# A change to a kernel

A Trainium2 kernel in raw Bass. Each change is traced through the code before it is run; then its result is given, and at the end why.

## The inputs

From the reference program:

~~~python
kernel_name = 'mk_decoder_postln_d2_seqx_r4_91c077'
~~~

The reference program's inputs, by name, type and shape:

~~~text
x: float32 [8, 256, 512]
ctx_2048: float32 [8, 256, 512]
mask_BxSxS2_ff0: float32 [8, 256, 256]
L0_attn_Wq: float32 [512, 2048]
L0_attn_Wk: float32 [512, 1024]
L0_attn_Wv: float32 [512, 1024]
L0_attn_Wg: float32 [512, 8]
L0_attn_Wc: float32 [2048, 512]
L0_attn_bc: float32 [512]
L0_ffn_w_router: float32 [512, 128]
L0_ffn_w_gate: float32 [512, 2048]
L0_ffn_w_up: float32 [512, 2048]
L0_ffn_w_down: float32 [256, 512]
L0_ffn_amplitudes: float32 [128, 8, 2]
L0_ffn_expert_scale: float32 [128]
L0_ffn_shared_w_gate: float32 [512, 512]
L0_ffn_shared_w_up: float32 [512, 512]
L0_ffn_shared_w_down: float32 [512, 512]
L1_attn_Wq: float32 [512, 512]
L1_attn_Wk: float32 [128, 512]
L1_attn_Wv: float32 [128, 512]
L1_attn_memory: float32 [128, 128]
L1_attn_memory_norm: float32 [128, 1]
L1_attn_memory_weight: float32 [1]
L1_xattn_wq: float32 [512, 512]
L1_xattn_bq: float32 [512]
L1_xattn_wk: float32 [512, 512]
L1_xattn_bk: float32 [512]
L1_xattn_wv: float32 [512, 512]
L1_xattn_bv: float32 [512]
L1_xattn_wo: float32 [512, 512]
L1_xattn_bo: float32 [512]
L1_ffn_router_w: float32 [8, 512]
L1_ffn_down_w: float32 [8, 16, 512]
L1_ffn_up_w: float32 [8, 512, 16]
~~~

## The kernel

This version passes the check below. Parts that the changes do not touch are left out, as marked.

~~~python
from contextlib import ExitStack
import numpy as np
import concourse.bass as bass
from concourse import mybir
F32 = mybir.dt.float32
F32R = mybir.dt.float32r
BF16 = mybir.dt.bfloat16
I32 = mybir.dt.int32
ALU = mybir.AluOpType
ACTF = mybir.ActivationFunctionType
AX = mybir.AxisListType
NT = 16
# ... lines 13 to 18 left out
        self.sem, self.base, self.by = sem, base, by
# ... lines 20 to 47 left out
class Kit:
# ... lines 49 to 65 left out
    def flag(self, name, n, by=1):
        f = Flag(self.sem(name), self.told.get(name, 0), by)
# ... lines 68 to 113 left out
        self.K, self.tiles, self.by_act, self.after = K, list(tiles), by_act, after
# ... lines 115 to 233 left out
    before = [0] + [NT + 8 * k for k in range(6)]
# ... lines 235 to 1073 left out
def experts0(K, apart):
# ... lines 1075 to 1108 left out
        base, q = 80 * (p // 2), p % 2
# ... lines 1110 to 1148 left out
    def banks():
        for tick in range(first, last):
# ... lines 1151 to 1153 left out
            if tick < 159:
                for v in out_at.get(tick, ()):
                    R.use(("e_out", v), 1, o_add.upto(v + 1), among=among)
            for v in flip_at.get(tick, ()):
                R.use(("e_flip", v), 1, u_lo.upto(v + 1), among=among)
            if tick >= 159:
                for v in out_at.get(tick, ()):
# ... lines 1161 to 1174 left out
    def tensor(e):
# ... lines 1176 to 1264 left out
        for tick in range(first, last):
# ... lines 1266 to 1270 left out
            if tick < 159:
                for v in out_at.get(tick, ()):
                    out(v)
            for v in flip_at.get(tick, ()):
                flip(v)
            if tick >= 159:
                for v in out_at.get(tick, ()):
# ... lines 1278 to 1289 left out
    def scalar(e):
        for tick in range(first, last):
# ... lines 1292 to 1319 left out
            for v in flip_at.get(tick, ()):
# ... lines 1321 to 1354 left out
    def vector(e):
# ... lines 1356 to 1404 left out
        def add_out(tick):
            for v in out_at.get(tick, ()):
# ... lines 1407 to 1411 left out
        for tick in range(first, last):
# ... lines 1413 to 1423 left out
            for v in flip_at.get(tick, ()):
# ... lines 1425 to 1489 left out
                last_.then_inc(w_lo.sem, 1)
            if tick in down_at:
                k, c = down_at[tick], (2, 4, 0)[down_at[tick]]
                e.wait_ge(*d_hi.upto(k + 1))
                for a in (0, 1):
                    last_ = e.tensor_tensor(DL[:, c + a, :], dst[:, a, :], DH[:, c + a, :].bitcast(F32), ALU.subtract)
                last_.then_inc(d_lo.sem, 1)
            yield
    def sync(e):
        def fetch(w):
            k = w % 10
            if k < 2:
                for a, name in enumerate(("sgate", "sup")):
                    e.dma_start(sg[:, :, 256 * a:256 * a + 256], d[name][:, :, 256 * k:256 * k + 256]).then_inc(in_w.sem, 16)
            else:
                e.dma_start(sg[:, :, :], d["gu"][k - 2]).then_inc(in_w.sem, 16)
        def down(k):
            c = (2, 4, 0)[k]
            e.dma_start(dst[:, :, :], d["wd"][:, c:c + 2, :]).then_inc(in_d.sem, 16)
        for tick in range(first, last):
            if tick == first:
                for x in second_half:
                    e.wait_ge(*x)
                e.dma_start(dst[:, :, :].rearrange("p a c -> p (a c)")[:, 0:512].rearrange("p (k c) -> p k c", k=KC),
                            d["wr"]).then_inc(in_r.sem, 16)
                fetch(0)
            if tick == -4:
                e.wait_ge(*r_hi.upto(1))
                e.wait_ge(*r_lo.upto(1))
                down(0)
                e.wait_ge(*w_lo.upto(1))
                fetch(1)
            if tick == -2:
                for x in old:
                    e.wait_ge(*x)
                e.dma_start(am[:, :, :], d["amp"]).then_inc(in_am.sem, 16)
                e.dma_start(es[:, :], d["es"].rearrange("(n a) -> n a", a=1)).then_inc(in_am.sem, 16)
            if tick in down_at and down_at[tick] < 2:
                e.wait_ge(*d_lo.upto(down_at[tick] + 1))
                down(down_at[tick] + 1)
            if tick >= 0 and tick in split_at and split_at[tick] < 19:
                e.wait_ge(*w_lo.upto(split_at[tick] + 1))
                fetch(split_at[tick] + 1)
            yield
    K.late, K.loadable, K.past_tiles, K.last_split = norms[2:], K.cross_ends, last, max(split_at) + 1
    K.early = (*K.cross_ends, w_lo.upto(20), d_lo.upto(3), r_mm.upto(4), t_mm.upto(152))
    K.ends = (o_mm.upto(48), u_hi.upto(48), o_add.upto(48), t_add.upto(112), w_lo.upto(20), d_lo.upto(3), t_mul.upto(U), *K.cross_ends)
    return Stage(last - first, banks, tensor, scalar, vector, gpsimd, sync)
def attention1(K):
    nc, d, PS, xN, idF = K.nc, K.d, K.PS, K.xN, K.idF
    J, B = 16, 8
    ends, came, late, loadable, early = K.ends, list(K.tx), K.late, K.loadable, K.early
    W = Places(K, 0)
    WH, WL = W("aWH", [128, KC, 768], F32R), W("aWL", [128, KC, 768], F32R)
    wst = K.nc.alloc_sbuf_tensor_at("awst", [128, KC, 768], F32, offset=W.at)
    XH, XL = [], []
    for i in range(2):
        XH.append(W(f"aXH{i}", [128, KC, 256], F32R))
        XL.append(W(f"aXL{i}", [128, KC, 256], F32R))
    QH = [W(f"aQH{i}", [128, 2, 256], F32R) for i in range(2)]
    QL = [W(f"aQL{i}", [128, 2, 256], F32R) for i in range(2)]
    KH, KL, vT = W("aKH", [128, 256], F32R), W("aKL", [128, 256], F32R), W("avT", [128, 256])
    qr = [W(f"aqr{i}", [128, 2, 256]) for i in range(2)]
    e1, sgm = [W("ae0", [128, 2, 256])], [W("sgm0", [128, 2, 256])]
    qs, ks = [W("aqs0", [128, 4, 2, 256], F32R)], [W("aks0", [128, 4, 256], F32R)]
    V = [W("aV0", [128, 2, 8, 32])]
    mw, w1, w0 = W("amw", [128, 1]), W("aw1", [128, 1]), W("aw0", [128, 1])
    mem = W("mem", [128, 130])
    M = [W(f"aM{i}", [128, 2, 16]) for i in range(2)]
    rc, rm = W("arc", [128, 2, 16, 1]), W("arm", [128, 2, 2, 1])
    assert W.at <= K.floor + 44160 + 32768
    qs += [W(f"aqs{i}", [128, 4, 2, 256], F32R) for i in (1, 2, 3)]
    e1.append(W("ae1", [128, 2, 256]))
    sgm.append(W("sgm1", [128, 2, 256]))
    PT = W("aPT", [128, 8, 2, 512])
    ks += [W(f"aks{i}", [128, 4, 256], F32R) for i in (1, 2)]
    V += [W(f"aV{i}", [128, 2, 8, 32]) for i in (1, 2)]
    nT = W("anT", [128, 2, 512])
    mh, ml = W("amh", [16, 256], F32R), W("aml", [16, 256], F32R)
    oN, am = W("aoN", [128, 2, 2, 8, 16]), W("aam", [128, 2, 2, 128])
# ... lines 1570 to 1581 stand in the diff
        put(base - 4, 4, "rows", j)
        for g in (0, 1):
            put(base + 4 * g + 5, 3, "pv", j, g)
        for lag, what in ((11, "fin"), (14, "n1"), (15, "n2"), (16, "n3"), (17, "n4")):
            put(base + lag, 7, what, j)
    put(-27, 7, "gate", 0)
    for i in range(10):
        put(8 * J - 28 + 2 * i, 8, "next_load", 0, i)
    for i in (0, 1):
        put(8 * J - 14 + 4 * i, 8, "next_split", 0, i)
    for p in (0, 1):
        for i in range(4):
            if p:
                put(10 + i, 7, "late_tile", p, i)
            put(5 + 12 * p + i, 7, "late_apply", p, i)
        put(3 + 12 * p, 7, "late_stats", p)
        put(4 + 12 * p, 7, "late_root", p)
    for n in range(11):
        put(-34 + n // 2, 5, "split", 0, n)
    first, alone, last = min(at), -17, max(at) + 1
    plan = [(slot, [what for _, _, what in sorted(at.get(slot, ()), key=lambda x: x[:2])]) for slot in range(first, last)]
    in_w, in_mem, in_mw = K.dma("dma_w"), K.dma("dma_mem", 3), K.dma("dma_mem_weight")
    in_k = [K.dma("dma_stack_k%d" % y, 6 * (3 - y // 2)) for y in range(3)]
    in_q = [K.dma("dma_stack_q%d" % z, 24) for z in range(4)]
    r_in = K.dma("dma_rows_in", 4 * J)
    w_hi, w_lo = K.flag("act_w_hi", 11), K.flag("pool_w_lo", 11)
    g_exp, g_out = K.flag("act_gate", 1), K.flag("dve_gates", 3)
    cleared, ones = K.flag("pool_cleared", 6), K.flag("pool_ones", 3)
    x_mm, x_hi, x_lo = K.flag("pe_turned", B), K.flag("act_x_hi", B), K.flag("dve_x_lo", B)
    k_mm, k_hi, k_lo = K.flag("pe_keys", B), K.flag("act_k_hi", B), K.flag("dve_k_lo", B)
    u_mm, v_in = K.flag("pe_project", B), K.flag("dve_values", B)
    v_mm, v_out = K.flag("pe_values", B), K.flag("act_values", B)
    q_mm, q_raw, q_hi, q_lo = (K.flag("pe_qk", 2 * J), K.flag("act_q", 2 * J), K.flag("act_q_hi", 2 * J),
                               K.flag("pool_q_lo", J))
    l_min, l_max, l_exp, l_out = K.flag("pool_min", J), K.flag("pool_max", J), K.flag("act_elu", J), K.flag("pool_elu", J)
    e_mm, e_out = K.flag("pe_memory", J), K.flag("dve_memory", J)
    s_mm, s_max = K.flag("pe_scores", 8 * J), K.flag("dve_max", 8 * J)
    m_mm, m_hi, m_lo = K.flag("pe_max_turned", J), K.flag("act_max_hi", J), K.flag("dve_max_lo", J)
    t_mm, t_exp = K.flag("pe_scores_turned", 8 * J), K.flag("act_exp", 8 * J)
    p_mm, p_out = K.flag("pe_attended", 2 * J), K.flag("act_attended", 2 * J)
    f_mm, f_out = K.flag("pe_fin", J), K.flag("dve_quotient", J)
    added = K.flag("pool_added", 4 * J)
    blocks = [(4, 0), (4, 1), (5, None)] + [(m, h) for m in range(4) for h in (0, 1)]
    nth, of_tile, n_added = {}, {}, 0
    R, rooms = K.rooms, K.rooms.of
    norms = {}
    for what, j, i in (step for _, slot in plan for step in slot):
        bt = j // 2
        if what in ("fin", "memory"):
            for q in (0, 1):
                n_added += 1
                nth[what, j, q] = n_added, of_tile.get(2 * bt + q)
                of_tile[2 * bt + q] = n_added
                K.tx[2 * bt + q] = (added.upto(n_added),)
        elif what == "n1" and j % 2 and j < 15:
            norms[j] = Norm(K, (j - 1, j), False)
    norms[15] = Norm(K, (14, 15), True)
    def banks():
        for _, slot in plan:
            for what, j, i in slot:
                bt = j // 2
                if what == "turn_hi":
                    R.take(("a_turn", bt), 2)
                elif what == "turn_lo":
                    R.give(("a_turn", bt), 2, x_lo.upto(bt + 1))
                elif what == "key":
                    R.use(("a_key", bt), 1, k_lo.upto(bt + 1))
                elif what == "value":
                    R.use(("a_value", bt), 1, v_in.upto(bt + 1))
                elif what == "query":
                    R.use(("a_query", j, i), 1, q_hi.upto(2 * j + i + 1))
                elif what == "value_turn":
                    R.use(("a_value_turn", bt), 1, v_out.upto(bt + 1))
                elif what == "scores":
                    R.use(("a_s", j, i), 2, s_max.upto(8 * j + i + 1))
                elif what == "rows":
                    R.use(("a_m", j), 1, m_lo.upto(j + 1), pack=True)
                elif what == "turned":
                    R.use(("a_t", j, i), 2, t_exp.upto(8 * j + i + 1))
                elif what == "pv":
                    R.use(("a_pv", j, i), 1, p_out.upto(2 * j + i + 1), pack=True)
                elif what in ("fin", "memory"):
# ... lines 1664 to 1673 left out
    def tensor(e):
# ... lines 1675 to 1680 left out
        for at_slot, slot in plan:
            if at_slot in (-28, alone):
                for w in early if at_slot == -28 else ends:
                    e.wait_ge(*w)
            for what, j, i in slot:
# ... lines 1686 to 1709 left out
                elif what == "query":
# ... lines 1711 to 1723 left out
                elif what == "memory":
# ... lines 1725 to 1791 left out
    def scalar(e):
        for w in loadable:
            e.wait_ge(*w)
        for at_slot, slot in plan:
            if at_slot in (-28, alone):
                for w in early if at_slot == -28 else ends:
                    e.wait_ge(*w)
            for what, j, i in slot:
# ... lines 1800 to 1820 left out
                elif what == "query":
# ... lines 1822 to 1866 left out
    def vector(e):
        step = K.steps(e, "dve_step")
        for at_slot, slot in plan:
            if at_slot in (-28, alone):
                for w in early if at_slot == -28 else ends:
                    e.wait_ge(*w)
            for what, j, i in slot:
# ... lines 1874 to 1881 left out
                elif what == "gate":
                    e.wait_ge(*g_exp.upto(1))
                    step(e.tensor_scalar(w1[:, :], w1[:, :], 1.0, None, ALU.add))
                    e.reciprocal(w1[:, :], w1[:, :]).then_inc(g_out.sem, 1)
                    e.wait_ge(*g_out.upto(1))
                    e.tensor_scalar(w0[:, :], w1[:, :], -1.0, 1.0, ALU.mult, ALU.add).then_inc(g_out.sem, 1)
                    e.wait_ge(*in_mem.upto(3))
                    e.tensor_scalar(mem[:, 0:128], mem[:, 0:128], w1[:, 0:1], None, ALU.mult).then_inc(g_out.sem, 1)
                elif what == "late_tile":
                    late[j].early(e, step, i, i + 1)
                elif what == "late_stats":
                    late[j].stats(e, step, 4)
                    late[j].seed(e, step)
                elif what == "late_root":
                    late[j].newton(e, step)
                    late[j].hand_over(e)
                elif what == "key":
                    b = rooms["a_key", bt][0]
                    if bt:
                        e.wait_ge(*in_k[(bt - 1) % 3].upto(6 * ((bt - 1) // 3 + 1)))
                    e.wait_ge(*k_hi.upto(bt + 1))
                    e.tensor_tensor(KL[:, :], PS[:, b, 0:256], KH[:, :].bitcast(F32), ALU.subtract).then_inc(k_lo.sem, 1)
                elif what == "value":
                    if bt:
                        e.wait_ge(*v_mm.upto(bt))
                    e.wait_ge(*u_mm.upto(bt + 1))
                    e.tensor_copy(vT[:, :], PS[:, rooms["a_value", bt][0], 0:256]).then_inc(v_in.sem, 1)
                elif what == "memory":
                    b = rooms["a_memory", j][0]
                    if j:
                        e.wait_ge(*added.upto(nth["memory", j - 1, 1][0]))
                    e.wait_ge(*e_mm.upto(j + 1))
                    v = PS[:, b:b + 2, :].rearrange("p q (a c) -> p q a c", a=2)
                    step(e.reciprocal(rm[:, :, :, :], v[:, :, :, 128:129]))
                    e.tensor_tensor(am[:, :, :, :], v[:, :, :, 0:128], rm[:, :, :, :].broadcast_to([128, 2, 2, 128]),
                                    ALU.mult).then_inc(e_out.sem, 1)
                elif what == "scores":
                    b = rooms["a_s", j, i][0]
                    if j >= 2 and i == 0:
                        e.wait_ge(*m_mm.upto(j - 1))
                    e.wait_ge(*s_mm.upto(8 * j + i + 1))
                    e.tensor_reduce(M[j % 2][:, :, :].rearrange("x q (h c) -> x h q c", h=2)[:, :, :, i],
                                    PS[:, b:b + 2, :].rearrange("p h (q k) -> p h q k", q=2), AX.X,
                                    ALU.max).then_inc(s_max.sem, 1)
                elif what == "rows":
                    b = rooms["a_m", j][0]
                    e.wait_ge(*m_hi.upto(j + 1))
                    if j:
                        e.wait_ge(*r_in.upto(4 * j))
                    e.scalar_tensor_tensor(out=ml[:, :], in0=PS[0:16, b, 0:256], scalar=-1.0, in1=mh[:, :].bitcast(F32),
                                           op0=ALU.mult, op1=ALU.subtract).then_inc(m_lo.sem, 1)
                elif what == "fin":
                    b = rooms["a_fin", j][0]
                    if j:
                        e.wait_ge(*added.upto(nth["fin", j - 1, 1][0]))
                    e.wait_ge(*f_mm.upto(j + 1))
                    v = PS[:, b:b + 2, :].rearrange("p q (h c) -> p q h c", c=32)
                    step(e.reciprocal(rc[:, :, :, :], v[:, :, :, 16:17]))
                    e.tensor_tensor(oN[:, :, :, :, :].rearrange("p q a h c -> p q (a h) c"), v[:, :, :, 0:16],
                                    rc[:, :, :, :].broadcast_to([128, 2, 16, 16]), ALU.mult).then_inc(f_out.sem, 1)
                elif j in norms and j < 15:
                    if what == "n1":
                        norms[j].stats(e, step)
                    elif what == "n2":
                        norms[j].seed(e, step)
                    elif what == "n3":
                        norms[j].newton(e, step)
                    elif what == "n4":
                        norms[j].apply_dve(e)
            yield
    def gpsimd(e):
        for w in loadable:
            e.wait_ge(*w)
        def clear(y):
            e.memset(ks[y][:, :, :].bitcast(F32), 1.0).then_inc(ones.sem, 1)
            e.memset(V[y][:, :, :, 16:32], 0.0).then_inc(cleared.sem, 1)
            e.wait_ge(*cleared.upto(2 * y + 1))
            e.memset(V[y][:, :, :, 16:17], 1.0).then_inc(cleared.sem, 1)
            e.wait_ge(*cleared.upto(2 * y + 2))
        for at_slot, slot in plan:
# ... lines 1962 to 1969 stand in the diff
                    m, h = blocks[i]
                    e.wait_ge(*w_hi.upto(i + 1))
                    e.tensor_tensor(part(WL, m, h), source(m, h), part(WH, m, h).bitcast(F32),
                                    ALU.subtract).then_inc(w_lo.sem, 1)
                elif what == "query" and i:
                    if j >= 2:
                        e.wait_ge(*in_q[(j - 2) % 4].upto(6 * ((j - 2) // 4 + 1)))
                    e.wait_ge(*q_raw.upto(2 * j + 2))
                    e.wait_ge(*q_hi.upto(2 * j + 2))
                    e.tensor_tensor(QL[j % 2][:, :, :], qr[j % 2][:, :, :], QH[j % 2][:, :, :].bitcast(F32),
                                    ALU.subtract).then_inc(q_lo.sem, 1)
                    e.wait_ge(*q_lo.upto(j + 1))
                    e.tensor_scalar(e1[j % 2][:, :, :], qr[j % 2][:, :, :], 0.0, None, ALU.min).then_inc(l_min.sem, 1)
                    e.wait_ge(*l_min.upto(j + 1))
                    e.tensor_scalar(qr[j % 2][:, :, :], qr[j % 2][:, :, :], 0.0, -1.0, ALU.max, ALU.add).then_inc(l_max.sem, 1)
                elif what == "next_split":
                    if i == 0:
                        for w in (*(f.upto(24) for f in in_q), *(f.upto(6 * (3 - y // 2)) for y, f in enumerate(in_k)),
                                  l_out.upto(J), l_exp.upto(J), v_mm.upto(B)):
                            e.wait_ge(*w)
                    K.next_split(e, i)
                elif what == "elu":
                    if j >= 2:
                        e.wait_ge(*e_mm.upto(j - 1))
                    e.wait_ge(*l_max.upto(j + 1))
                    e.wait_ge(*l_exp.upto(j + 1))
                    e.tensor_tensor(sgm[j % 2][:, :, :], e1[j % 2][:, :, :], qr[j % 2][:, :, :], ALU.add).then_inc(l_out.sem, 1)
                elif what in ("memory", "fin"):
                    e.wait_ge(*(e_out if what == "memory" else f_out).upto(j + 1))
                    for q in (0, 1):
                        t, before = 2 * bt + q, nth[what, j, q][1]
                        c = slice(256 * mp, 256 * mp + 256)
                        src = (am[:, q, :, :].rearrange("p a c -> p (a c)") if what == "memory" else
                               oN[:, q, :, :, :].rearrange("p a h c -> p (a h c)"))
                        for w in came[t] if before is None else (added.upto(before),):
                            e.wait_ge(*w)
                        e.tensor_tensor(xN[:, t, c], src, xN[:, t, c], ALU.add).then_inc(added.sem, 1)
            yield
    def sync(e):
        for at_slot, slot in plan:
            if at_slot == first:
                for w in loadable:
                    e.wait_ge(*w)
                e.dma_start(wst[:, :, :], d["aw"]).then_inc(in_w.sem, 16)
            elif at_slot == -28:
                for w in early:
                    e.wait_ge(*w)
                e.dma_start(mw[:, :], d["memw"].rearrange("(a n) -> a n", a=1).broadcast_to([128, 1])).then_inc(in_mw.sem, 16)
                for h in (0, 1):
                    e.dma_start(mem[64 * h:64 * h + 64, 0:128],
                                d["mem"].rearrange("(p h r) c -> h r p c", h=2, r=16)[h]).then_inc(in_mem.sem, 16)
                e.dma_start(mem[:, 128:129], d["memn"].rearrange("(p h r) c -> h r p c", h=2, r=16),
                            allow_slow_non_contiguous=True).then_inc(in_mem.sem, 16)
            for what, j, i in slot:
                bt, z, y = j // 2, j % 4, (j // 2) % 3
                if what == "key":
                    e.wait_ge(*k_hi.upto(bt + 1))
                    e.wait_ge(*k_lo.upto(bt + 1))
                    if bt < 3:
                        e.wait_ge(*ones.upto(y + 1))
                    else:
                        e.wait_ge(*t_mm.upto(8 * (2 * bt - 4)))
                    for r, s in enumerate((KH, KL, KH)):
                        for h in (0, 1):
                            e.dma_start(ks[y][64 * h + 16 * r:64 * h + 16 * r + 16, :, :].bitcast(F32),
                                        s[64 * h:64 * h + 64, :].bitcast(F32)).then_inc(in_k[y].sem, 16)
                elif what == "query" and i:
                    if j >= 4:
                        e.wait_ge(*t_mm.upto(8 * (j - 3)))
                    elif j == 1:
                        for w in ends:
                            e.wait_ge(*w)
                    e.wait_ge(*q_hi.upto(2 * j + 2))
                    for r in (0, 1, 2):
                        if r == 2:
                            e.wait_ge(*q_lo.upto(j + 1))
                        for h in (0, 1):
                            e.dma_start(qs[z][64 * h + 16 * r:64 * h + 16 * r + 16, :, :, :].bitcast(F32),
                                        (QL if r == 2 else QH)[j % 2][64 * h:64 * h + 64, :, :].bitcast(F32)
                                        ).then_inc(in_q[z].sem, 16)
# ... lines 2050 to 2068 left out
def cross1(K):
# ... lines 2070 to 2117 left out
    def put(slot, order, what, j, i=0):
        at.setdefault(slot, []).append((order, len(at), (what, j, i)))
# ... lines 2120 to 2126 left out
    for i, what in enumerate(("late1", "late2", "late3", "late4")):
        put((2, 6, 10, 12)[i], 6, what, 0)
    for j in range(J):
        base = 8 * j
# ... lines 2131 to 2165 left out
        if j % 2:
            for i, what in zip({5: (24, 24, 25, 26), 7: (16, 16, 16, 16)}.get(j, (22, 23, 26, 29)), ("n1", "n2", "n3", "n4")):
# ... lines 2168 to 2170 left out
    plan = [(slot, [what for _, _, what in sorted(at.get(slot, ()), key=lambda x: x[:2])]) for slot in range(first, last)]
# ... lines 2172 to 2202 left out
    def banks():
        R = K.self_rooms
        for at_slot, slot in plan:
            if at_slot == alone:
# ... lines 2207 to 2263 left out
    def tensor(e):
        for at_slot, slot in plan:
            if at_slot == alone:
# ... lines 2267 to 2407 left out
    def scalar(e):
        for at_slot, slot in plan:
            if at_slot == alone:
# ... lines 2411 to 2489 left out
    def vector(e):
# ... lines 2491 to 2495 left out
        for at_slot, slot in plan:
            if at_slot == alone:
# ... lines 2498 to 2648 left out
    def gpsimd(e):
        step = K.steps(e, "pool_step")
        for at_slot, slot in plan:
            if at_slot == alone:
# ... lines 2653 to 2708 left out
    def sync(e):
        for at_slot, slot in plan:
            if at_slot == alone:
# ... lines 2712 to 3183 left out
~~~

## The check

Each version is built for the chip and then run in the instruction-level simulator with its race detector on. The run must end, and the outputs must be finite and agree with the reference within bounds. A version can fail by a data race, a semaphore race, a deadlock, NaN or inf, wrong values, a read of memory that it has not written, or a refusal by the build. The simulator fills memory that was never written with NaN and refuses most reads of bytes that still belong to an earlier tile. The race detector takes semaphore waits and drains, with what follows from them, as order. Queue order serves between TensorE's matmuls and transposes, except in the row-tile case below; on another engine it does not order a compute instruction's write after an earlier compute instruction's read, whatever the distance. It also counts as data races, when nothing orders them, two engines on one PSUM bank and 32-partition quadrant, reads included; two matmuls from different row tiles of one tiling mode into one bank and quadrant; and two Pool instructions in which different Q7 cores both read or both write the same 16 partitions, the cores being counted from each operand's start partition. A wait on an engine's compute instruction covers its earlier compute instructions. Most reads of SBUF or PSUM bytes last written under another tensor's name are refused, padding included.

## Change 1, to the kernel above

~~~diff
--- before.py
+++ after.py
@@ -1570,12 +1570,13 @@
     at = {}
     def put(slot, order, what, j, i=0):
         at.setdefault(slot, []).append((order, len(at), (what, j, i)))
+    behind_rows = {("memory", 0, 0): 6, ("memory", 1, 0): 9}
     for j in range(J):
         base = 8 * j
         for lead, what, i in (((28, "turn_hi", 0), (27, "turn_lo", 0), (26, "key", 0), (25, "value", 0), (24, "query", 0),
                                (23, "value_turn", 0), (22, "query", 1), (20, "elu", 0), (11, "memory", 0)) if j % 2 == 0 else
                               ((28, "query", 0), (26, "query", 1), (24, "elu", 0), (18, "memory", 0))):
-            put(base - lead, 6, what, j, i)
+            put(base - lead + behind_rows.get((what, j, i), 0), 6, what, j, i)
         for u in range(8):
             put(base - 13 + u, 0, "scores", j, u)
             put(base + u, 1, "turned", j, u)
@@ -1962,8 +1963,8 @@
             if at_slot in (-28, alone):
                 for w in early if at_slot == -28 else ends:
                     e.wait_ge(*w)
-                for y in (0,) if at_slot == -28 else (1, 2):
-                    clear(y)
+            for y in {-28: (0,), -12: (1, 2)}.get(at_slot, ()):
+                clear(y)
             for what, j, i in slot:
                 bt, mp = j // 2, j % 2
                 if what == "split":
~~~

### Trace

1. Hunk 1 adds `behind_rows`, moving "memory" 0 from slot -11 to -5 and "memory" 1 from 8-18=-10 to -1. Touched: PSUM rooms `a_memory`, `sgm`, `am`, `xN`, flags `e_mm`, `e_out`, `added`. Hunk 2 moves Pool's `clear(1)`, `clear(2)` from slot -17 to -12; `clear(0)` stays at -28. Touched: `ks[1..2]`, `V[1..2]`, `ones`, `cleared`.

2. Does slot -12 exist? `plan` runs over `range(first, last)`, first = -34, so each slot is visited. The Pool wait on `ends` stays under `if at_slot in (-28, alone)`, so -12 comes after it, and the later area holding `ks[1]` and `V[1]` is free.

3. Are the clears in time? Key of j=2 (bt=1) is at 16-26=-10; sync waits `ones.upto(2)`, issued by Pool at -12. Key of j=4 is at 6 and waits `ones.upto(3)`. The value turn of j=2 is at -7. Before -12 Pool has elu 1 at -16, which needs only `l_max` and `l_exp`, so nothing holds the clears in a circle. `cleared` still climbs 3, 4, 5, 6 and `clear` waits between its two V memsets. If PE gets V's padding order through Pool's progress, pv of j=2 (slot 21) follows memory 2 at 5, which consumes elu 2 from Pool slot -4, after -12.

4. Order of the memory steps: -5, -1, 5, 6 for j=0..3, with fin 0 at 11. The sequence is unchanged, so `nth` keeps 1,2 / 3,4 / 5,6 and `e_out.upto(j+1)` keeps its meaning. Ties inside a slot: order 6 has no other entry at -5 or -1, and a stable sort keeps insertion order elsewhere.

5. `sgm` reuse: elu 2 is at 16-20=-4 and waits `e_mm.upto(1)`; PE memory 0 is at -5. Elu 3 is at 24-24=0 and waits `e_mm.upto(2)`; PE memory 1 is at -1. Each producer precedes its waiter by one slot. With a delay one slot larger, memory 0 would share a slot with elu 2; the numbers 6 and 9 hold.

6. Deadlock across DVE and Pool: DVE memory 1 (slot -1) waits `added.upto(2)`, given by Pool memory 0 at -5. Pool there waits `e_out.upto(1)` from DVE slot -5. DVE memory 2 (slot 5) waits `added.upto(4)`, from Pool slot -1. No printed wait points forward. PSUM rooms are recomputed by `banks()` in the new plan order; memory's release is DVE's step in the same slot. The allocator's body is left out.

7. `xN`: memory writes tiles 0 and 1 after their turn at -28/-27; moving later does not approach another printed read, and fin 0 waits `added` through `before`. `am` is rewritten only after `added`.

8. Which order did the early memory supply indirectly? Pool query 2 at -6 writes `e1[0]`, read by Pool elu 0 at -20. Formerly Pool's memory 0 at -11 waited `e_out`, behind `e_mm`, behind elu 0; now that wait comes at -5, after the write. The Trainium skill (GPSIMD reference) says consecutive Pool instructions are no barrier between cores, and the detector grants no queue order to a write after a read here. Another path: Pool first waits `q_raw.upto(6)`, from ACT's write of `qr[0]`. That ACT write itself must follow elu 0's read of `qr[0]`; if ACT waits `l_out` there, Pool's write is ordered too.

9. Query 3 is the same: `e1[1]` and `qr[1]` at -2, elu 1 at -16, memory 1 now at -1. ACT's waits in "query" are left out. They might be an explicit `l_out`, or might lean on `q_mm` with PE's memory ahead of PE's query. In the latter case -8 before -5 might open a race on `qr[0]`, unless another wait of ACT covers elu 0. The printed style favours an explicit wait: elu carries its own `e_mm.upto(j - 1)` although Pool's memory already implied it. No printed line proves the race.

10. Forecast: the printed waits close the moved steps and clears. The riskiest access is Pool's and ACT's reuse of `e1` and `qr` for j=2 and 3, closed on the Pool side by `e.wait_ge(*q_raw.upto(2 * j + 2))` provided ACT waits for the elu. A pass is likelier; a data race is the main alternative.

Verdict before the run: it passes the check (chance of passing: 69 in 100).

### Result

The version passed the check.

## Why change 1 passed

A near version deadlocked:

~~~text
DeadlockException: Deadlock detected!
simulate(): machine quiescent with 15 timeline(s) still parked — deadlock:
  Core 0: PL waits for an instruction of its own.
  Core 0: PL is stuck at I-27796 (EventSemaphore, just before kernel.py:1997): pool_max (Sem214) is 2 and must be >= 3. PL I-27805 (TensorScalarPtr, kernel.py:1985) would add 1, but comes 5 instructions after this wait, on the same engine; 13 more instructions would add to it.
  Core 0: SP is stuck at I-28932 (DMACopy, kernel.py:2048): act_q_hi (Sem126) is 101 and must be >= 102. ACT I-18743 (Activation, kernel.py:1829) would add 1, but comes 3 instructions after I-18738, where ACT is stuck; 26 more instructions would add to it.
[cut]
~~~

From that version to this one:

~~~diff
--- before.py
+++ after.py
@@ -1571,5 +1571,5 @@
     def put(slot, order, what, j, i=0):
         at.setdefault(slot, []).append((order, len(at), (what, j, i)))
-    behind_rows = {("memory", 0, 0): 6, ("memory", 1, 0): 9, ("query", 2, 1): 3}
+    behind_rows = {("memory", 0, 0): 6, ("memory", 1, 0): 9}
     for j in range(J):
         base = 8 * j
~~~

Pool runs its steps in plan order, so a delay breaks the kernel when it moves a Pool step past the Pool step that waits for its count. Elu 2 stands at 16-20=-4 and waits `e.wait_ge(*l_max.upto(j + 1))`, a count of 3. Only Pool's own "query" i=1 adds to it, by `ALU.max, ALU.add).then_inc(l_max.sem, 1)`. In the passing version that query stands at 16-22=-6, ahead of elu 2.

The near version had `("query", 2, 1): 3`, which puts it at -3, behind. The message fits: `pool_max` is 2 and must be >= 3, and the missing add comes 5 instructions later on the same engine. With 13 more to come, 2+1+13 makes the 16 of J. The rule is from the code and the message: an in-order engine cannot wait for its own later instruction.

The two delays that remain keep their order. PE's memory 0 at -5 and memory 1 at -1 precede elu 2 at -4 and elu 3 at 0, which wait `e_mm.upto(j - 1)`. The clears at -12 precede the keys at -10 and 6, whose sync waits on `ones`. What orders the reuse of `qr` and `e1` on the ACT side is in left-out lines. The pass settles nothing about the chip.

The trace in hindsight. Steps 5 and 6 decided it: the moved memory steps stay ahead of the elu steps that wait for them, and no printed wait in or on a moved step points forward. Neither sets elu 2 at -4 against its query at -6 through `l_max`, the order the near version broke.

Step 8 is false in "Pool first waits `q_raw.upto(6)`": for j=2 the first wait is `in_q[0].upto(6)`, and `q_raw.upto(6)` follows. The conclusion does not depend on it. Step 6 is false in "No printed wait points forward" if taken over all engines: sync's "query" of j=5 at 40-26=14 waits `t_mm.upto(16)`, whose last "turned" step stands at 8+7=15. That wait is on another engine and the change does not touch it.

Steps 8 and 9 rested on ACT's left-out waits. For Pool's write of `e1` that was not needed: `e.wait_ge(*q_lo.upto(j + 1))` stands before it and waits on Pool's own subtract, and by the check's rule such a wait covers the earlier elu. So step 10 is false in closing `e1` by `q_raw` with a proviso on ACT. For ACT's write of `qr` the result settles that the detector found no race, not which line orders it. Step 6 left the allocator open; the run met no fault there.

To carry over. When single steps of a slot plan are delayed, compare each new slot with the slot of every step that waits for its count, on the same engine as well as on others: here a query delayed past its own elu stops Pool for ever.
